# Layernorm pre-pass: moving the statistics of four node groups to ScalarE, reordering the per-group pipeline on VectorE and ScalarE, and deferring part of the slot lookups

A Trainium2 kernel in raw Bass, reviewed for correctness before it was run.

## The reference

~~~python
import numpy as np
import jax
import jax.numpy as jnp
def _softmax(x, axis=-1):
    return jax.nn.softmax(x, axis=axis)
def _gelu(x):
    return jax.nn.gelu(x, approximate=True)
def _silu(x):
    return jax.nn.silu(x)
def _sigmoid(x):
    return jax.nn.sigmoid(x)
def _layernorm(x, axis=-1, eps=1e-05):
    m = jnp.mean(x, axis=axis, keepdims=True)
    v = jnp.var(x, axis=axis, keepdims=True)
    return (x - m) / jnp.sqrt(v + eps)
def _scatter_add(tgt, idx, src, axis=0):
    return tgt.at[idx].add(src)
def _segment_sum(src, seg, n):
    return jax.ops.segment_sum(src, seg, n)
kernel_name = 'mk_gnn_resnorm_d2_gnn_r64_092025'
def setup_inputs(seed: int=0):
    np.random.seed(seed)
    _w = jnp.asarray
    def _rec_inputs():
        import jax
        import jax.numpy as jnp
        _gk = jax.random.key(seed)
        x = -0.0003713 + 1 * jax.random.normal(jax.random.fold_in(_gk, 1), (50000, 256), jnp.float32)
        src = jax.random.randint(jax.random.fold_in(_gk, 2), (12500,), 0, 50000, jnp.int32)
        dst = jnp.minimum((50000 * jax.random.uniform(jax.random.fold_in(_gk, 3), (12500,)) ** 2.0).astype(jnp.int32), 49999)
        _o = jnp.argsort(dst, stable=True)
        src = src[_o]
        dst = dst[_o]
        return (x, src, dst)
    x, src, dst = _rec_inputs()
    def _L0_gnn_setup():
        import jax, jax.numpy as jnp
        import numpy as np
        N_NODES = 50000
        N_EDGES = 25000
        H_SIZE = 256
        HEADS = 8
        HEAD_DIM = H_SIZE // HEADS
        NEG_SLOPE = 0.2
        key = jax.random.key(seed)
        k_x, k_e, k_w, k_as, k_ad, k_b = jax.random.split(key, 6)
        x = jax.random.normal(k_x, (N_NODES, H_SIZE), dtype=jnp.float32)
        edge_index = jax.random.randint(k_e, (2, N_EDGES), 0, N_NODES, dtype=jnp.int64)
        scale = 1.0 / np.sqrt(H_SIZE)
        W = jax.random.normal(k_w, (H_SIZE, HEADS, HEAD_DIM), dtype=jnp.float32) * scale
        att_src = jax.random.normal(k_as, (HEADS, HEAD_DIM), dtype=jnp.float32) * scale
        att_dst = jax.random.normal(k_ad, (HEADS, HEAD_DIM), dtype=jnp.float32) * scale
        bias = jnp.zeros((H_SIZE,), dtype=jnp.float32)
        return {'x': x, 'edge_index': edge_index, 'W': W, 'att_src': att_src, 'att_dst': att_dst, 'bias': bias}
    _L0_gnn_all = _L0_gnn_setup()
    _L0_gnn_in = {k: v for k, v in _L0_gnn_all.items() if k in ('W', 'att_src', 'att_dst', 'bias')}
    del _L0_gnn_all
    def _L1_gnn_setup():
        import jax, jax.numpy as jnp
        import numpy as np
        N_NODES = 20000
        N_EDGES = 5000
        D = 256
        N_LAYERS = 3
        BN_EPS = 1e-05
        key = jax.random.key(seed)
        ks = jax.random.split(key, 5)
        x = jax.random.normal(ks[0], (N_NODES, D), dtype=jnp.float32)
        src = jax.random.randint(ks[1], (N_EDGES,), 0, N_NODES)
        dst = jax.random.randint(ks[2], (N_EDGES,), 0, N_NODES)
        scale = 1.0 / np.sqrt(D)
        thetas = jax.random.normal(ks[3], (N_LAYERS, D, D), dtype=jnp.float32) * scale
        phis = jax.random.normal(ks[4], (N_LAYERS, D, D), dtype=jnp.float32) * scale
        gammas = jnp.ones((N_LAYERS, D), dtype=jnp.float32)
        betas = jnp.zeros((N_LAYERS, D), dtype=jnp.float32)
        return {'x': x, 'src': src, 'dst': dst, 'thetas': thetas, 'phis': phis, 'gammas': gammas, 'betas': betas}
    _L1_gnn_all = _L1_gnn_setup()
    _L1_gnn_in = {k: v for k, v in _L1_gnn_all.items() if k in ('thetas', 'phis', 'gammas', 'betas')}
    del _L1_gnn_all
    return {'x': x, 'src': src, 'dst': dst, 'L0_gnn_W': _L0_gnn_in['W'], 'L0_gnn_att_src': _L0_gnn_in['att_src'], 'L0_gnn_att_dst': _L0_gnn_in['att_dst'], 'L0_gnn_bias': _L0_gnn_in['bias'], 'L1_gnn_thetas': _L1_gnn_in['thetas'], 'L1_gnn_phis': _L1_gnn_in['phis'], 'L1_gnn_gammas': _L1_gnn_in['gammas'], 'L1_gnn_betas': _L1_gnn_in['betas']}
def reference(x, src, dst, L0_gnn_W, L0_gnn_att_src, L0_gnn_att_dst, L0_gnn_bias, L1_gnn_thetas, L1_gnn_phis, L1_gnn_gammas, L1_gnn_betas):
    import jax
    import jax.numpy as jnp
    def _L0_gnn_ref(x, edge_index, W, att_src, att_dst, bias):
        import jax, jax.numpy as jnp
        import numpy as np
        N_NODES = 50000
        N_EDGES = 25000
        H_SIZE = 256
        HEADS = 8
        HEAD_DIM = H_SIZE // HEADS
        NEG_SLOPE = 0.2
        N = x.shape[0]
        h = jnp.einsum('nf,fhd->nhd', x, W)
        a_src = jnp.sum(h * att_src, axis=-1)
        a_dst = jnp.sum(h * att_dst, axis=-1)
        src = edge_index[0]
        dst = edge_index[1]
        e = jax.nn.leaky_relu(a_src[src] + a_dst[dst], NEG_SLOPE)
        e_max = jax.ops.segment_max(e, dst, num_segments=N)
        e_exp = jnp.exp(e - e_max[dst])
        denom = jax.ops.segment_sum(e_exp, dst, num_segments=N)
        alpha = e_exp / (denom[dst] + 1e-16)
        msg = h[src] * alpha[:, :, None]
        out = jax.ops.segment_sum(msg, dst, num_segments=N)
        out = out.reshape(N, -1) + bias
        return jax.nn.relu(out)
    def _L1_gnn_ref(x, src, dst, thetas, phis, gammas, betas):
        import jax, jax.numpy as jnp
        import numpy as np
        N_NODES = 20000
        N_EDGES = 5000
        D = 256
        N_LAYERS = 3
        BN_EPS = 1e-05
        N = x.shape[0]
        for l in range(thetas.shape[0]):
            xi = x[src]
            xj = x[dst]
            e = jax.nn.relu((xj - xi) @ thetas[l].T + xi @ phis[l].T)
            agg = jax.ops.segment_max(e, src, num_segments=N)
            agg = jnp.where(agg < -1e+30, 0.0, agg)
            mu = agg.mean(axis=0)
            var = agg.var(axis=0)
            x = jax.nn.relu((agg - mu) * jax.lax.rsqrt(var + BN_EPS) * gammas[l] + betas[l])
        return x
    edge_index = jnp.stack([src, dst])
    x = _layernorm(x + _L0_gnn_ref(x, edge_index, L0_gnn_W, L0_gnn_att_src, L0_gnn_att_dst, L0_gnn_bias), axis=-1)
    x = _layernorm(x + _L1_gnn_ref(x, src, dst, L1_gnn_thetas, L1_gnn_phis, L1_gnn_gammas, L1_gnn_betas), axis=-1)
    return x
_drawn_inputs = setup_inputs
def setup_inputs(seed=0):
    import zlib
    import numpy as np
    out = dict(_drawn_inputs(seed))
    spreads = {'L0_gnn_bias': (0.0, 0.1), 'L1_gnn_gammas': (1.0, 0.2), 'L1_gnn_betas': (0.0, 0.1)}
    factors = {'L0_gnn_att_src': 2.667, 'L0_gnn_att_dst': 6.821}
    for name, (base, spread) in spreads.items():
        noise = np.random.default_rng([zlib.crc32(name.encode()), seed]).standard_normal(out[name].shape)
        drawn = base * np.exp(spread * noise) if base else spread * noise
        out[name] = jnp.asarray(drawn.astype(out[name].dtype))
    for name, factor in factors.items():
        out[name] = (out[name] * factor).astype(out[name].dtype)
    return out
~~~

## The kernel before

This version passed the check below.

Parts that the change does not touch are left out, as marked.

~~~python
from contextlib import ExitStack
import struct
import concourse.bass as bass
from concourse import mybir
from concourse.alu_op_type import AluOpType as ALU
ACT = mybir.ActivationFunctionType
AX = mybir.AxisListType
F32 = mybir.dt.float32
I32 = mybir.dt.int32
P = 128
N = 50000
E = 12500
D = 256
H = 8
HD = D // H
L = 3
G = 4
SUP = G * P
NS = -(-E // SUP)
EP = NS * SUP
NC = EP // P
EPS = 1e-5
SLOPE = 0.2
BIG = 1e30
SKIP = 65536
ZERO_SLOT = EP - 1
assert E < EP and EP < P * P and N < SKIP
MID = 25000
UP = 24872
DOWN = 57895
PAD_ID = 57384
PAD_KEY = struct.unpack("<f", struct.pack("<I", ((PAD_ID - UP) << 16) | PAD_ID))[0]
IDP = 125
IDC = E // IDP
assert IDP * IDC == E and MID - UP >= 128 and DOWN - N < SKIP // 2 + DOWN
NB = P // H
BQ = EP // NB
assert NB * BQ == EP
PR = 10
PG = N // (P * PR)
PTAIL = N - PG * P * PR
PRE_RING = 4
PRE_SORT = 4
PRE_BIG = 8
assert 0 < PTAIL <= P
DENSE_RING = 7
ROOT = 16
assert ROOT * ROOT == D
def gnn(nc, x, src, dst, w, att_src, att_dst, bias, theta_t, phi_t, gammas, betas, out):
    ctx = ExitStack()
    with ctx:
        def sem(name):
            return ctx.enter_context(nc.semaphore(name))
        def sb(name, shape, dt=F32):
            return ctx.enter_context(nc.sbuf_tensor(name, shape, dt))
        same_dram = nc.dram_tensor("same", (EP,), F32).ap()
        next_dram = nc.dram_tensor("next_same", (EP,), F32).ap()
        neg_dram = nc.dram_tensor("not_same", (EP,), F32).ap()
        end_dram = nc.dram_tensor("last_of", (EP,), F32).ap()
        slot_dram = nc.dram_tensor("slot_of", (P * (-(-N // P)), 1), I32).ap()
        score_dram = nc.dram_tensor("scores", (H, EP), F32).ap()
        alpha_dram = nc.dram_tensor("alphas", (H, EP), F32).ap()
        xd_dram = nc.dram_tensor("x_dst", (EP, D), F32).ap()
        x1_dram = nc.dram_tensor("x1", (N, D), F32).ap()
        x1s_dram = nc.dram_tensor("x1_src", (EP, D), F32).ap()
        agg_dram = [nc.dram_tensor(f"agg{l}", (EP, D), F32).ap() for l in range(L - 1)]
        big = sb("big", [P, NS * 2 * SUP])
        ARENA = 21504
        arena = sb("arena", [P, ARENA])
        def part_of(lo, n, rows=P):
            assert lo + n <= ARENA
            return arena[0:rows, lo:lo + n]
# ... lines 73 to 87 left out
        D_DST, S_SRC, D_SRC, S_DST, D_END, S_END = range(6)
        ps = ctx.enter_context(nc.psum_tensor("ps", [P, 8, 512], F32))
# ... lines 90 to 223 left out
        LISTS = 18432
# ... lines 225 to 252 left out
        MR = 3
# ... lines 254 to 266 left out
        RC = 3
# ... lines 268 to 282 left out
        FX = 4
        FT = 4
# ... lines 285 to 310 left out
        RING_USES = PG + 1 - PRE_BIG
        def pre_rows(g):
            if in_big(g):
                lo = NS * 2 * SUP - (PRE_SORT + PRE_BIG - g) * PR * D
                return big[:, lo:lo + PR * D].rearrange("p (r f) -> p r f", r=PR)
            return pre[:, ring_use(g) % PRE_RING, :, :]
        def loaded(e, g):
            if in_big(g):
                e.wait_ge(s_big_x[(g - PRE_SORT) * 2 // PRE_BIG], 16)
            else:
                e.wait_ge(s_rows_in[ring_use(g) % PRE_RING], 16 * (ring_use(g) // PRE_RING + 1))
        def all_stored(e):
            for b in range(PRE_RING):
                e.wait_ge(s_rows_stored[b], 16 * len(range(b, RING_USES, PRE_RING)))
            for k in range(PRE_BIG):
                e.wait_ge(s_big_stored[k], 16)
        def node_rows(g):
            if g == PG:
                return slice(PG * P * PR, N), PTAIL, 1
            return slice(g * P * PR, (g + 1) * P * PR), P, PR
        def setup_pool(pl):
# ... lines 332 to 346 left out
            pl.memset(mean_w[:, :], 1.0 / D).then_inc(s_const, 1)
            pl.iota(node_end.bitcast(I32), pattern=[[P * PR, PG + 1], [0, NS]], base=P * PR, channel_multiplier=0).then_inc(s_const, 1)
            pl.memset(head_of[:, :, :], 1.0).then_inc(s_const, 1)
            pl.memset(slot_fill, ZERO_SLOT).then_inc(s_const, 1)
# ... lines 351 to 363 left out
        CONST = 18
        SIGNS = 9
        def setup_sync(sp):
            for k, ids in enumerate((dst, src)):
                sp.dma_start(ids_i[0:IDP, k, :], ids[0:E].rearrange("(p q) -> p q", q=IDC)).then_inc(s_ids, 16)
            sp.dma_start(rbias[:, :], bias.partition_broadcast(P)).then_inc(s_bias, 16)
            sp.dma_start(w_sb[:, :, :], w.rearrange("(k p) n -> p k n", p=P)).then_inc(s_params, 16)
            sp.dma_start(att[:, 0, :], att_src.partition_broadcast(P)).then_inc(s_params, 16)
            sp.dma_start(att[:, 1, :], att_dst.partition_broadcast(P)).then_inc(s_params, 16)
            with nc.allow_non_contiguous_dma(reason="small"):
                sp.dma_start(bias_t[:, :], bias.rearrange("(j p) -> p j", p=P)).then_inc(s_params, 16)
                for t, a in enumerate((gammas, betas)):
                    sp.dma_start(gb[:, t, :, :], a).then_inc(s_params, 16)
            sp.wait_ge(s_const, CONST)
            sp.dma_start(slot_dram.rearrange("(p r) c -> p (r c)", p=P), slot_fill).then_inc(s_slot_init, 16)
        PARAMS = 6 * 16
# ... lines 380 to 399 left out
        ROW_PIECES = {0: (1, 0, 4), 1: (1, 4, 7), 2: (1, 7, 10), 4: (2, 0, 4), 5: (2, 4, 7), 6: (2, 7, 10), 8: (3, 0, 4), 9: (3, 4, 7), 10: (3, 7, 10)}
        turned_keys = [bank[5][:, 0:2 * P], bank[6][:, 0:2 * P]]
        def sort_dve(v):
# ... lines 403 to 414 left out
            def flip_partition(k):
                nonlocal n
                v.tensor_scalar(sort_buf[cur], sort_buf[cur], sign_col[:, k:k + 1], None, ALU.mult).then_inc(s_sort, 1)
                n += 1
                done()
# ... lines 420 to 492 left out
        SORT_MARKS, SORTED = sort_sizes()
# ... lines 494 to 502 left out
        def lists_dve(v):
# ... lines 504 to 522 left out
            s(v.tensor_tensor(cont, ext[:, :, 1:P + 2], ext[:, :, 0:P + 1], ALU.is_equal))
            v.scalar_tensor_tensor(end_id, cont[:, :, 1:P + 1], float(SKIP), ext[:, :, 1:P + 1], ALU.mult, ALU.add).then_inc(s_lists, 1)
            v.tensor_scalar(s_mask[:, 0, :], cont[:, 1, 0:P], BIG, -BIG, ALU.mult, ALU.add).then_inc(s_masks, 1)
            v.tensor_scalar(s_mask[:, 1, :], cont[:, 1, 1:P + 1], -1.0, 1.0, ALU.mult, ALU.add).then_inc(s_masks, 1)
            v.wait_ge(s_lists_turned, 6)
            quad = bank[0].rearrange("p (i q) -> p i q", q=P)
            v.tensor_scalar(idx[:, D_DST:S_SRC + 1, :], quad[:, 0:2, 0:NC], -1.0, float(N - 1), ALU.add, ALU.min).then_inc(s_idx, 1)
            v.tensor_scalar(idx[:, D_SRC:S_DST + 1, :], quad[:, 2:4, 0:NC], float(N - 1), None, ALU.min).then_inc(s_idx, 1)
            v.tensor_scalar(idx[:, D_END:S_END + 1, :], bank[1].rearrange("p (i q) -> p i q", q=P)[:, 0:2, 0:NC], -1.0, None, ALU.add).then_inc(s_idx, 1)
        def lists_pe(pe):
            pe.wait_ge(s_const, CONST)
# ... lines 534 to 567 left out
                ins.then_inc(s_weights, 1)
                v.wait_ge(s_weights, n)
            for a in range(2):
                for k in range(2):
                    s(v.tensor_tensor(watt, w_sb[:, k, :], att[:, a, :], ALU.mult))
                    s(v.tensor_reduce(v_att[:, a, k, :], watt.rearrange("p (h d) -> p h d", h=H), AX.X, ALU.add))
        def first_pe(pe):
            pe.wait_ge(s_const, 3)
            pe.wait_ge(s_decoded, 8)
            pe.transpose(bank[4][0:1, 0:P], ext[:, 1, 1:2], ident[:, :]).then_inc(s_first_turned, 1)
        def first_dve(v):
            n = 0
            def s(ins):
                nonlocal n
                n += 1
                ins.then_inc(s_first, 1)
                v.wait_ge(s_first, n)
            v.wait_ge(s_const, CONST)
            s(v.tensor_copy(node_end, node_end.bitcast(I32)))
            v.wait_ge(s_first_turned, 1)
            s(v.tensor_copy(tile_first[:, :], bank[4][0:1, 0:P].rearrange("p (t g) -> p t g", g=G)[:, 0:NS, 0]))
            s(v.tensor_tensor(node_end, node_end, tile_first[:, :].unsqueeze(1).to_broadcast([1, PG + 1, NS]), ALU.is_ge))
            s(v.tensor_reduce(tiles_f[:, :], node_end, AX.X, ALU.add))
            s(v.tensor_scalar(tiles_needed[:, :], tiles_f[:, :], 1.0, None, ALU.add))
        SLOTS_EARLY = 11
        SLOTS_STEPS = 7
        def slot_lookup(pl, c, signal):
            pl.indirect_dma_start(slot[:, c:c + 1], None, slot_dram[:, :],
                                  bass.IndirectOffsetOnAxis(ap=idx[:, S_DST, c:c + 1], axis=0)).then_inc(signal, 16)
        def slots_pool(pl):
            pl.wait_ge(s_idx, 3)
            pl.wait_ge(s_slot_init, 16)
            for c in range(NC):
                pl.indirect_dma_start(slot_dram[:, :], bass.IndirectOffsetOnAxis(ap=idx[:, S_END, c:c + 1], axis=0),
                                      slot_of_pos[:, c:c + 1], None, bounds_check=N - 1, oob_is_err=False).then_inc(s_slot_put, 16)
            pl.wait_ge(s_slot_put, 16 * NC)
            for c in range(SLOTS_EARLY * G):
                slot_lookup(pl, c, s_slot_got)
        def pre_load(a, use):
            g = group_at(use)
            rows, p, r = node_rows(g)
            b, u = use % PRE_RING, use // PRE_RING
            if u:
                a.wait_ge(s_rows_stored[b], 16 * u)
            a.dma_start(pre[0:p, b, 0:r, :], x[rows, :].rearrange("(p r) f -> p r f", r=r)).then_inc(s_rows_in[b], 16)
        def big_load_sync(sp):
            n = PRE_BIG // 2
            for i in range(2):
                lo = NS * 2 * SUP - (2 - i) * n * PR * D
                first = (PRE_SORT + i * n) * P * PR
                sp.dma_start(big[:, lo:lo + n * PR * D].rearrange("p (k q) -> p k q", k=n),
                             x[first:first + n * P * PR, :].rearrange("(k p r) f -> p k (r f)", p=P, r=PR)).then_inc(s_big_x[i], 16)
        def pre_store(a, g):
            rows, p, r = node_rows(g)
            stored = s_big_stored[g - PRE_SORT] if in_big(g) else s_rows_stored[ring_use(g) % PRE_RING]
            a.wait_ge(s_pre_normed, g + 1)
            a.dma_start(x1_dram[rows, :].rearrange("(p r) f -> p r f", r=r), pre_rows(g)[0:p, 0:r, :]).then_inc(stored, 16)
        def row_bias_dve(v):
            v.wait_ge(s_bias, 16)
            v.tensor_scalar(rbias[:, :], rbias[:, :], 0.0, None, ALU.max).then_inc(s_rbias, 1)
            v.wait_ge(s_rbias, 1)
        def rows_add(v, g, lo, hi):
# ... lines 630 to 633 left out
        def rows_sum_act(a, g):
            if g > 1:
                a.wait_ge(s_row_squares, g - 1)
            for n in range(PR):
                a.wait_ge(s_row_sum, PR * g + n + 1)
                a.activation(row_unused[:, n, :], pre_rows(g)[:, n, :], ACT.Copy, accum_out=row_sum[:, n:n + 1]).then_inc(s_row_ready, 1)
            a.wait_ge(s_row_ready, PR * (g + 1))
            a.activation(row_mean[:, g, :], row_sum[:, :], ACT.Copy, scale=-1.0 / D).then_inc(s_row_mean, 1)
        def rows_square_act(a, g):
            a.wait_ge(s_row_mean, g + 1)
            for n in range(PR):
                m = a.activation(row_unused[:, n, :], pre_rows(g)[:, n, :], ACT.Square, bias=row_mean[:, g, n:n + 1],
                                 accum_out=row_var[:, g, n:n + 1])
            m.then_inc(s_row_squares, 1)
            a.wait_ge(s_row_squares, g + 1)
            if g > 1:
                a.wait_ge(s_pre_newton, 5 * (g - 1))
            a.activation(std[:, g % 2, :], row_var[:, g, :], ACT.Sqrt, scale=1.0 / D, bias=eps_b[:, :]).then_inc(s_pre_std, 1)
        def rows_finish(v, g):
            d, i = step[:, :], inv[:, g % PRE_RING, :]
            v.wait_ge(s_pre_std, g + 1)
            v.reciprocal(i, std[:, g % 2, :]).then_inc(s_pre_newton, 1)
            v.tensor_scalar(d, row_var[:, g, :], 1.0 / D, EPS, ALU.mult, ALU.add).then_inc(s_pre_newton, 1)
            v.wait_ge(s_pre_newton, 5 * g + 2)
            v.tensor_tensor(d, d, i, ALU.mult).then_inc(s_pre_newton, 1)
            v.wait_ge(s_pre_newton, 5 * g + 3)
            v.scalar_tensor_tensor(d, d, -0.5, i, ALU.mult, ALU.mult).then_inc(s_pre_newton, 1)
            v.wait_ge(s_pre_newton, 5 * g + 4)
            v.scalar_tensor_tensor(i, d, 1.5, i, ALU.add, ALU.mult).then_inc(s_pre_newton, 1)
            v.wait_ge(s_pre_newton, 5 * g + 5)
            v.tensor_tensor(shift[:, g % PRE_RING, :], row_mean[:, g, :], i, ALU.mult).then_inc(s_pre_shift, 2)
        def newtons(g):
            return 5 * g if g <= PRE_SORT else 5 * PRE_SORT + 4 * (g - PRE_SORT)
        def rbias_dve(v):
            v.wait_ge(s_bias, 16)
        def rbias_dve(v):
            v.wait_ge(s_rbias, 1)
            v.tensor_copy(rbias_ps, rbias[:, :]).then_inc(s_rbias, 1)
            v.wait_ge(s_rbias, 2)
        def pre_stats(v, g):
            rows, p, r = node_rows(g)
            e, c = g % 2, g - PRE_SORT
            y = pre_rows(g)[0:p, 0:r, :]
            loaded(v, g)
            v.tensor_tensor(y, y, rbias_ps[0:p, :].unsqueeze(1).to_broadcast([p, r, D]), ALU.add).then_inc(s_pre_sum, 1)
            v.wait_ge(s_pre_sum, c + 1)
            for n in range(r):
                m = v.bn_stats(stat[0:p, e, n, :], y[:, n, :])
            m.then_inc(s_pre_stat, 1)
            v.wait_ge(s_pre_stat, c + 1)
            if g > 1:
                v.wait_ge(s_pre_std, g - 1)
            for n in range(r):
                m = v.bn_aggr(mv[0:p, e, n, :], stat[0:p, e, n, :])
            m.then_inc(s_pre_mv, 1)
        def pre_std(a, g):
            rows, p, r = node_rows(g)
            e = g % 2
            a.wait_ge(s_pre_mv, g - PRE_SORT + 1)
            a.wait_ge(s_pre_newton, newtons(g - 1))
            a.activation(std[0:p, e, 0:r], mv[0:p, e, 0:r, 1], ACT.Sqrt, bias=eps_b[0:p, :]).then_inc(s_pre_std, 1)
        def pre_finish(v, g):
            rows, p, r = node_rows(g)
            b, e = g % PRE_RING, g % 2
            near, off, d = recip_ps[0:p, 0:r], offset_ps[0:p, 0:r], step[0:p, 0:r]
            v.wait_ge(s_pre_std, g + 1)
            if g >= PRE_RING:
                v.wait_ge(s_pre_normed, g - PRE_RING + 1)
            v.reciprocal(near, std[0:p, e, 0:r]).then_inc(s_pre_newton, 1)
            v.wait_ge(s_pre_newton, newtons(g) + 1)
            v.scalar_tensor_tensor(d, mv[0:p, e, 0:r, 1], EPS, near, ALU.add, ALU.mult).then_inc(s_pre_newton, 1)
            v.scalar_tensor_tensor(off, mv[0:p, e, 0:r, 0], -1.0, near, ALU.mult, ALU.mult).then_inc(s_pre_newton, 1)
            v.wait_ge(s_pre_newton, newtons(g) + 2)
            v.scalar_tensor_tensor(d, d, -0.5, near, ALU.mult, ALU.mult).then_inc(s_pre_newton, 1)
            v.wait_ge(s_pre_newton, newtons(g) + 4)
            v.scalar_tensor_tensor(inv[0:p, b, 0:r], d, 1.5, near, ALU.add, ALU.mult).then_inc(s_pre_shift, 1)
            v.scalar_tensor_tensor(shift[0:p, b, 0:r], d, 1.5, off, ALU.add, ALU.mult).then_inc(s_pre_shift, 1)
        def pre_norm(a, g):
            rows, p, r = node_rows(g)
            b = g % PRE_RING
            a.wait_ge(s_pre_shift, 2 * g + 2)
            for n in range(r):
                o = pre_rows(g)[0:p, n, :]
                m = a.activation(o, o, ACT.Identity, scale=inv[0:p, b, n:n + 1], bias=shift[0:p, b, n:n + 1])
            m.then_inc(s_pre_normed, 1)
        def gat_pool(pl):
            pl.wait_ge(s_idx, 3)
            pl.wait_ge(s_first_turned, 1)
            for t in range(NS):
                par = t % 2
                if t > 1:
                    pl.wait_ge(s_row_turned, 4 * (t - 1))
                    pl.wait_ge(s_xd_stored[par], 16 * (t // 2))
                for a, k, got in ((1, D_DST, s_dst_got), (0, D_SRC, s_src_got)):
                    for g in range(G):
                        pl.indirect_dma_start(rows_in[:, par, a, g, :], None, x[:, :],
                                              bass.IndirectOffsetOnAxis(ap=idx[:, k, t * G + g:t * G + g + 1], axis=0)).then_inc(got[par], 16)
        def gat_pe(pe):
# ... lines 732 to 769 left out
        def gat_keep_h(a, t):
# ... lines 771 to 774 left out
            for j in range(2):
                a.wait_ge(s_h_done, 2 * t + j + 1)
                a.activation(h_big[:, t, j, :], bank[5 + j], ACT.Identity, bias=bias_t[:, j:j + 1]).then_inc(s_h_kept, 1)
        def gat_score(v, t):
            par = t % 2
# ... lines 780 to 886 left out
        MSG_IN = 2 * 16
        def msg_dve(v):
            v.wait_ge(s_h_kept, 2 * NS)
            def sums(t):
# ... lines 891 to 899 left out
                else:
                    v.wait_ge(s_rows_stored[0], 16 * len(range(0, RING_USES, PRE_RING)))
                for j in range(2):
                    v.tensor_tensor_scan(num[:, par, j, :], same_b[:, b, :], al_ps[par][:, j, :],
                                         num[:, 1 - par, j, SUP - 1:SUP] if t else 0.0, ALU.mult, ALU.add).then_inc(s_num, 1)
            def rows(t):
                par = t % 2
                v.wait_ge(s_num_turned, t + 1)
                if t > 1:
                    v.wait_ge(s_x1_squares, G * (t - 1))
                for n in range(G):
                    v.scalar_tensor_tensor(x1_big[:, t, n, :], bank[n // 2][:, (n % 2) * D:(n % 2 + 1) * D], 0.0, xd[:, t % MR, n, :],
                                           ALU.max, ALU.add, accum_out=sum1[:, par, n:n + 1]).then_inc(s_x1_sum, 1)
                v.wait_ge(s_x1_sum, G * (t + 1))
                v.tensor_scalar(mean1[:, par, :], sum1[:, par, :], -1.0 / (D * ROOT), None, ALU.mult).then_inc(s_x1_mean, 1)
            def finish(t):
                par = t % 2
# ... lines 917 to 920 left out
                if t:
                    v.wait_ge(s_x1_shift, 2 * t)
                v.reciprocal(near, std1[:, par, :]).then_inc(s_x1_newton, 1)
                v.wait_ge(s_x1_newton, 4 * t + 1)
                v.scalar_tensor_tensor(d, var1[:, par, :], EPS, near, ALU.add, ALU.mult).then_inc(s_x1_newton, 1)
                v.scalar_tensor_tensor(off, mean1[:, par, :], float(ROOT), near, ALU.mult, ALU.mult).then_inc(s_x1_newton, 1)
                v.wait_ge(s_x1_newton, 4 * t + 2)
                v.scalar_tensor_tensor(d, d, -0.5, near, ALU.mult, ALU.mult).then_inc(s_x1_newton, 1)
                v.wait_ge(s_x1_newton, 4 * t + 4)
                v.scalar_tensor_tensor(inv1[:, par, :], d, 1.5, near, ALU.add, ALU.mult).then_inc(s_x1_shift, 1)
                v.scalar_tensor_tensor(shift1[:, par, :], d, 1.5, off, ALU.add, ALU.mult).then_inc(s_x1_shift, 1)
            in_steps([(3, finish), (0, sums), (1, rows)], NS)
        def msg_pe(pe):
            pe.wait_ge(s_h_kept, 2 * NS)
            pe.wait_ge(s_const, CONST)
            def alphas(t):
                pe.wait_ge(s_al_in[t % MR], 16 * (t // MR + 1))
                if t == 1:
                    pe.wait_ge(s_pre_shift, 2 * (PG + 1))
                if t > 1:
                    pe.wait_ge(s_num, 2 * (t - 1))
# ... lines 942 to 954 left out
        def msg_act(a):
            def stds(t):
# ... lines 957 to 960 left out
                for n in range(G):
                    a.activation(sq1[:, n, :], x1_big[:, t, n, :], ACT.Square, scale=1.0 / ROOT, bias=mean1[:, par, n:n + 1],
                                 accum_out=var1[:, par, n:n + 1]).then_inc(s_x1_squares, 1)
                a.wait_ge(s_x1_squares, G * (t + 1))
                a.activation(std1[:, par, :], var1[:, par, :], ACT.Sqrt, bias=eps_b[:, :]).then_inc(s_x1_std, 1)
            def normed(t):
                par = t % 2
# ... lines 968 to 973 left out
        def x1_pool(pl):
            all_stored(pl)
            for t in range(NS):
                pl.wait_ge(s_x1_normed, t + 1)
                for g in range(G):
                    pl.indirect_dma_start(x1_dram[:, :], bass.IndirectOffsetOnAxis(ap=idx[:, D_END, t * G + g:t * G + g + 1], axis=0),
                                          x1_big[:, t, g, :], None, bounds_check=N - 1, oob_is_err=False).then_inc(s_x1_put, 16)
            pl.wait_ge(s_x1_put, 16 * NC)
        def theta_sync(sp):
# ... lines 983 to 1001 left out
        def conv_sync(sp, l):
# ... lines 1003 to 1014 left out
            for s in range(first, NS + 3):
                if l < L - 1 and 0 <= s - 3:
                    store(s - 3)
                if s < (NS + 2 if l < L - 1 else NS):
                    masks(s)
            if l < L - 1:
                for par in range(2):
                    sp.wait_ge(s_agg_stored[par], 16 * tiles_before(par, l + 1, 0))
                sp.sem_inc(s_agg_ready, 1)
            if l == 0:
                for b in range(RC):
                    sp.wait_ge(s_x1s_stored[b], 16 * len(range(b, NS, RC)))
                sp.sem_inc(s_x1s_ready, 1)
        def first_pool(pl):
            for t in range(NS):
                b = t % RC
                if t >= RC:
                    pl.wait_ge(s_x1s_stored[b], 16 * (t // RC))
                    pl.wait_ge(s_conv_turned, turns_before(0, t - RC + 1))
                for a, k, got in ((1, S_DST, s_far_got), (0, S_SRC, s_near_got)):
                    for g in range(G):
                        pl.indirect_dma_start(conv_in[:, b, a, g, :], None, x1_dram[:, :],
                                              bass.IndirectOffsetOnAxis(ap=idx[:, k, t * G + g:t * G + g + 1], axis=0)).then_inc(got[b], 16)
        def later_pool(pl, l):
            pl.wait_ge(s_agg_ready, l)
            if l == 1:
                pl.wait_ge(s_x1s_ready, 1)
                pl.wait_ge(s_slot_got, 16 * G * SLOTS_EARLY)
            for t in range(NS):
                b = t % RC
                if l == 1:
                    for k in range(2):
                        if t == SLOTS_EARLY + k * SLOTS_STEPS:
                            pl.wait_ge(s_slot_late[k], 16 * G * SLOTS_STEPS)
                    for c in range(3 * t + min(t, 2), min(3 * t + min(t, 1) + 4, G * (NS - SLOTS_EARLY))):
                        slot_lookup(pl, SLOTS_EARLY * G + c, s_slot_late[c // (G * SLOTS_STEPS)])
                pl.wait_ge(s_conv_turned, turns_before(l, max(t - RC + 1, 0)))
                for g in range(G):
                    pl.indirect_dma_start(conv_in[:, b, 1, g, :], None, agg_dram[l - 1][:, :],
                                          bass.IndirectOffsetOnAxis(ap=slot[:, t * G + g:t * G + g + 1], axis=0)).then_inc(s_far_got[b], 16)
        def conv_pe(pe, l):
            if l == 0:
                pe.wait_ge(s_phi, L)
                pe.wait_ge(s_x1_sum, G * NS)
            def turn(t):
                b = t % RC
                pe.wait_ge(s_far_got[b], 64 * (ring_before(b, l, t) + 1))
                for n in range(4 if l == 0 else 2):
                    a, j = 1 - n // 2, n % 2
                    if n == 2:
# ... lines 1065 to 1071 left out
            def far(t):
                tl, par = l * NS + t, t % 2
                for j in range(2):
# ... lines 1075 to 1079 left out
                    m.then_inc(s_far_done, 1)
            def near(t):
                tl, par = l * NS + t, t % 2
                for j in range(2):
# ... lines 1084 to 1092 left out
            def products(t):
                far(t)
                if l == 0 or t:
                    near(t)
            def rows(t):
                tl = l * NS + t
                pe.wait_ge(s_conv_ends, 2 * tl + 2)
# ... lines 1100 to 1109 left out
        def conv_act(a, l):
            if l:
                a.wait_ge(s_bn_ready, l)
            def keep(t):
# ... lines 1114 to 1126 left out
                else:
                    for j in range(2):
                        a.activation(near_t[:, par, j, :], half(j, t), ACT.Relu, scale=bn_scale[:, j:j + 1], bias=bn_shift[:, j:j + 1]).then_inc(s_near_kept, 1)
                    for j in range(2):
                        a.wait_ge(s_conv_turned, turns_before(l, t) + j + 1)
                        a.activation(far_t[:, par, j, :], turn_bank[j], ACT.Relu, scale=bn_scale[:, j:j + 1], bias=bn_shift[:, j:j + 1]).then_inc(s_conv_kept, 1)
            def squares(t):
                tl = l * NS + t
                for j in range(2):
                    a.wait_ge(s_conv_ends, 2 * tl + j + 1)
                    if tl or j:
                        a.wait_ge(s_conv_squared, 2 * tl + j)
                    a.activation(sq, half(j, t), ACT.Square, accum_out=part[:, 1, j, t:t + 1]).then_inc(s_conv_squared, 1)
            def keep_rows(t):
                tl, par = l * NS + t, t % 2
# ... lines 1142 to 1147 left out
        def conv_dve(v, l):
            for t in range(NS):
# ... lines 1150 to 1159 left out
                for j in range(2):
                    v.wait_ge(s_conv_summed, 2 * tl + j + 1)
                    v.scalar_tensor_tensor(half(j, t), near_bank[j], 0.0, mask_n[:, tl % 2, :], ALU.max, ALU.mult,
                                           accum_out=part[:, 0, j, t:t + 1]).then_inc(s_conv_ends, 1)
                v.wait_ge(s_conv_ends, 2 * tl + 2)
        BN_STEPS = 12
# ... lines 1166 to 1188 left out
        def norm_act(a, l):
            a.wait_ge(s_bn_var, l + 1)
            a.activation(bn[:, 3, :], bn[:, 2, :], ACT.Sqrt, bias=eps_b[:, :]).then_inc(s_bn_std, 1)
        def last_state_dve(v):
            v.tensor_scalar(cvec[:, :], bn_shift[:, :], 0.0, None, ALU.max).then_inc(s_c_steps, 1)
            v.wait_ge(s_c_steps, 1)
            for j in range(2):
                v.wait_ge(s_c_turned, j)
                v.tensor_scalar(cmat[:, :], ones[:, 0:P], cvec[:, j:j + 1], None, ALU.mult).then_inc(s_c_steps, 1)
                v.wait_ge(s_c_steps, 2 + j)
            v.wait_ge(s_c_turned, 2)
# ... lines 1200 to 1202 left out
            v.wait_ge(s_c_steps, 5)
            v.tensor_scalar(cmean[:, 1:2], cmean[:, 0:1], -1.0 / D, None, ALU.mult).then_inc(s_c_steps, 1)
            v.wait_ge(s_c_steps, 6)
            v.tensor_scalar(c_ps, c_rows[:, :], cmean[:, 1:2], None, ALU.add).then_inc(s_c_steps, 1)
            v.tensor_scalar(cvec[:, :], cvec[:, :], cmean[:, 1:2], None, ALU.add).then_inc(s_c_steps, 1)
            v.wait_ge(s_c_steps, 8)
        def last_state_pe(pe):
# ... lines 1210 to 1218 left out
        def final_act(a):
            a.wait_ge(s_bn_ready, L)
            for t in range(NS):
                if t >= FT:
                    a.wait_ge(s_fin_turned, t - FT + 1)
                for j in range(2):
                    a.activation(fin_t[:, t % FT, j, :], half(j, t), ACT.Relu, scale=bn_scale[:, j:j + 1], bias=bn_shift[:, j:j + 1]).then_inc(s_state, 1)
        def final_pe(pe):
            def mean(t):
                par = t % 2
                pe.wait_ge(s_state, 2 * t + 2)
# ... lines 1230 to 1259 left out
        def final_pool(pl):
            pl.sem_inc(s_fin_progress, 1)
            def put(t):
                pl.wait_ge(s_fin_sum, t + 1)
                for g in range(G):
                    pl.indirect_dma_start(x1_dram[:, :], bass.IndirectOffsetOnAxis(ap=idx[:, S_END, t * G + g:t * G + g + 1], axis=0),
                                          x1_big[:, t, g, :], None, bounds_check=N - 1, oob_is_err=False).then_inc(s_fin_put[t % 2], 16)
            def landed(t):
                pl.wait_ge(s_fin_put[t % 2], 64 * (t // 2 + 1))
                pl.sem_inc(s_fin_progress, 1)
            in_steps([(0, put), (1, landed)], NS)
        def ring_uses(b, count=PG + 1):
            return (len(range(b, RING_USES, PRE_RING)) if b < PRE_RING else 0) + len(range(b, count, DENSE_RING))
        def dense_sync(sp):
            def load(g):
# ... lines 1275 to 1280 left out
                sp.wait_ge(s_fin_progress, sp.value_load(tiles_needed[0:1, g:g + 1], min_val=1, max_val=NS + 1))
                sp.dma_start(y_tile[0:p, b, 0:r, :], x1_dram[rows, :].rearrange("(p r) f -> p r f", r=r)).then_inc(s_rows_in[b], 16)
            def store(g):
                rows, p, r = node_rows(g)
                b = g % DENSE_RING
                sp.wait_ge(s_dense_normed, g + 1)
                sp.dma_start(out[rows, :].rearrange("(p r) f -> p r f", r=r), y_tile[0:p, b, 0:r, :]).then_inc(s_rows_stored[b], 16)
            in_steps([(DENSE_RING - 1, store), (0, load)], PG + 1)
            for b in range(DENSE_RING):
                sp.wait_ge(s_rows_stored[b], 16 * ring_uses(b))
        def dense_dve(v):
# ... lines 1292 to 1297 left out
            def normed(g):
# ... lines 1299 to 1301 left out
                v.wait_ge(s_dense_std, g + 1)
                v.reciprocal(i, std[0:p, g % 2, 0:r]).then_inc(s_dense_newton, 1)
                v.wait_ge(s_dense_newton, 4 * g + 1)
                v.scalar_tensor_tensor(d, i, -0.5, i, ALU.mult, ALU.mult).then_inc(s_dense_newton, 1)
                v.wait_ge(s_dense_newton, 4 * g + 2)
                v.scalar_tensor_tensor(d, var, EPS, d, ALU.add, ALU.mult).then_inc(s_dense_newton, 1)
                v.wait_ge(s_dense_newton, 4 * g + 3)
                v.scalar_tensor_tensor(inv_ps[0:p, g % 2, 0:r], d, 1.5, i, ALU.add, ALU.mult).then_inc(s_dense_newton, 1)
# ... lines 1310 to 1312 left out
        def dense_act(a):
            for g in range(PG + 1):
# ... lines 1315 to 1325 left out
                if g > 1:
                    a.wait_ge(s_dense_newton, 4 * (g - 1))
                a.activation(std[0:p, g % 2, 0:r], msq[0:p, b, 0:r], ACT.Sqrt, bias=eps_b[0:p, :]).then_inc(s_dense_std, 1)
        EARLY = PRE_SORT + NS
        @block.sync
# ... lines 1331 to 1353 left out
            x1_pool(pool)
            first_pool(pool)
            for l in range(1, L):
                later_pool(pool, l)
            final_pool(pool)
        @block.scalar
        def _(act):
            act.wait_ge(s_ids, 32)
            for use in range(PRE_SORT):
                pre_load(act, use)
            act.wait_ge(s_const, CONST)
            def pre_turnover(g):
                pre_norm(act, g)
                pre_store(act, g)
                if not in_big(g) and ring_use(g) and ring_use(g) - 1 + PRE_RING < RING_USES:
                    pre_load(act, ring_use(g) - 1 + PRE_RING)
            rows_sum_act(act, 0)
            rows_square_act(act, 0)
            for g in range(1, PRE_SORT):
                rows_sum_act(act, g)
                pre_turnover(g - 1)
                rows_square_act(act, g)
            pre_turnover(PRE_SORT - 1)
            act.wait_ge(s_params, PARAMS)
            for s in range(NS + 2):
                if s < NS:
                    gat_keep(act, s)
                if 1 <= s <= NS:
                    gat_keep_h(act, s - 1)
                    pre_std(act, PRE_SORT + s - 1)
                if 2 <= s:
                    pre_turnover(PRE_SORT + s - 2)
            for g in range(EARLY, PG + 1):
                if g == EARLY + 2:
                    soft_exp_act(act)
                pre_std(act, g)
                pre_turnover(g)
            msg_act(act)
            for l in range(L):
                conv_act(act, l)
                norm_act(act, l)
            final_act(act)
            dense_act(act)
        @block.vector
        def _(dve):
            keys_dve(dve)
            row_bias_dve(dve)
            sort_dve(dve)
            lists_dve(dve)
            rows_finish(dve, PRE_SORT - 1)
            rbias_dve(dve)
            weights_dve(dve)
            first_dve(dve)
            for t in range(NS):
                gat_score(dve, t)
                if t:
                    pre_finish(dve, PRE_SORT + t - 1)
                pre_stats(dve, PRE_SORT + t)
            g = EARLY
            soft_flags_dve(dve)
            soft_rows_dve(dve)
            def one_group():
                nonlocal g
                pre_finish(dve, g - 1)
                pre_stats(dve, g)
                g += 1
            soft_max_1(dve)
            one_group()
            soft_max_2(dve)
            one_group()
            soft_max_3(dve)
            one_group()
            soft_sum_1(dve)
            one_group()
            soft_sum_2(dve)
            one_group()
            soft_sum_3(dve)
            while g <= PG:
                one_group()
            pre_finish(dve, PG)
            theta_dve(dve)
            msg_dve(dve)
            for l in range(L):
                conv_dve(dve, l)
                norm_dve(dve, l)
            last_state_dve(dve)
            final_dve(dve)
            dense_dve(dve)
        @block.tensor
        def _(pe):
# ... lines 1444 to 1467 left out
def kernel(x, src, dst, L0_gnn_W, L0_gnn_att_src, L0_gnn_att_dst, L0_gnn_bias,
# ... lines 1469 to 1475 left out
    args = [nc.dram_tensor(name, a.shape, mybir.dt.from_np(a.dtype), kind="ExternalInput").ap() for name, a in arrays.items()]
    out = nc.dram_tensor("out", (N, D), F32, kind="ExternalOutput").ap()
# ... lines 1478 to 1481 left out
~~~

## The change

The change takes load off VectorE during the softmax phase. For four node groups VectorE only adds the bias with a running row sum, and ScalarE computes the squared deviations into idle PSUM banks in place of `bn_stats`/`bn_aggr`. Both engines' group loops are skewed by one, so VectorE starts the statistics of group g before finishing group g-1, and ScalarE takes the square root of g before normalising g-1. On the Pool queue only 12 slot lookups stay in `slots_pool`; the other 32 of the early set are issued at the start of layer 1.

~~~diff
--- before.py
+++ after.py
@@ -588,8 +588,9 @@
             s(v.tensor_copy(tile_first[:, :], bank[4][0:1, 0:P].rearrange("p (t g) -> p t g", g=G)[:, 0:NS, 0]))
             s(v.tensor_tensor(node_end, node_end, tile_first[:, :].unsqueeze(1).to_broadcast([1, PG + 1, NS]), ALU.is_ge))
             s(v.tensor_reduce(tiles_f[:, :], node_end, AX.X, ALU.add))
             s(v.tensor_scalar(tiles_needed[:, :], tiles_f[:, :], 1.0, None, ALU.add))
+        SLOTS_TAIL = 3
         SLOTS_EARLY = 11
         SLOTS_STEPS = 7
         def slot_lookup(pl, c, signal):
             pl.indirect_dma_start(slot[:, c:c + 1], None, slot_dram[:, :],
@@ -600,9 +601,9 @@
             for c in range(NC):
                 pl.indirect_dma_start(slot_dram[:, :], bass.IndirectOffsetOnAxis(ap=idx[:, S_END, c:c + 1], axis=0),
                                       slot_of_pos[:, c:c + 1], None, bounds_check=N - 1, oob_is_err=False).then_inc(s_slot_put, 16)
             pl.wait_ge(s_slot_put, 16 * NC)
-            for c in range(SLOTS_EARLY * G):
+            for c in range(SLOTS_TAIL * G):
                 slot_lookup(pl, c, s_slot_got)
         def pre_load(a, use):
             g = group_at(use)
             rows, p, r = node_rows(g)
@@ -664,13 +665,41 @@
             v.tensor_tensor(shift[:, g % PRE_RING, :], row_mean[:, g, :], i, ALU.mult).then_inc(s_pre_shift, 2)
         def newtons(g):
             return 5 * g if g <= PRE_SORT else 5 * PRE_SORT + 4 * (g - PRE_SORT)
         def rbias_dve(v):
-            v.wait_ge(s_bias, 16)
-        def rbias_dve(v):
             v.wait_ge(s_rbias, 1)
             v.tensor_copy(rbias_ps, rbias[:, :]).then_inc(s_rbias, 1)
             v.wait_ge(s_rbias, 2)
+        ACT_GROUPS = (PRE_SORT + NS, PRE_SORT + NS + 2, PRE_SORT + NS + 4, PRE_SORT + NS + 6)
+        assert len(ACT_GROUPS) <= PRE_SORT and ACT_GROUPS[-1] < PG
+        unused_bank = (0, 1, 2, 3, 6)
+        def mean_and_var(g):
+            rows, p, r = node_rows(g)
+            if g in ACT_GROUPS:
+                k = ACT_GROUPS.index(g)
+                return row_mean[:, k, :], row_var[:, k, :], float(ROOT)
+            return mv[0:p, g % 2, 0:r, 0], mv[0:p, g % 2, 0:r, 1], -1.0
+        def pre_sums(v, g):
+            mean, var, scale = mean_and_var(g)
+            c = g - PRE_SORT
+            y = pre_rows(g)
+            loaded(v, g)
+            for n in range(PR):
+                m = v.scalar_tensor_tensor(y[:, n, :], y[:, n, :], 0.0, rbias_ps, ALU.add, ALU.add, accum_out=row_sum[:, n:n + 1])
+                if n == 0:
+                    m.then_inc(s_pre_sum, 1)
+            m.then_inc(s_pre_stat, 1)
+            v.wait_ge(s_pre_stat, c + 1)
+            v.tensor_scalar(mean, row_sum[:, :], -1.0 / (D * ROOT), None, ALU.mult).then_inc(s_pre_mv, 1)
+        def pre_squares(a, g):
+            mean, var, scale = mean_and_var(g)
+            k = ACT_GROUPS.index(g)
+            a.wait_ge(s_pre_mv, g - PRE_SORT + 1)
+            for n in range(PR):
+                m = a.activation(bank[unused_bank[n // 2]][:, (n % 2) * D:(n % 2 + 1) * D], pre_rows(g)[:, n, :], ACT.Square,
+                                 scale=1.0 / ROOT, bias=mean[:, n:n + 1], accum_out=var[:, n:n + 1])
+            m.then_inc(s_row_squares, 1)
+            a.wait_ge(s_row_squares, PRE_SORT + k + 1)
         def pre_stats(v, g):
             rows, p, r = node_rows(g)
             e, c = g % 2, g - PRE_SORT
             y = pre_rows(g)[0:p, 0:r, :]
@@ -688,22 +717,24 @@
             m.then_inc(s_pre_mv, 1)
         def pre_std(a, g):
             rows, p, r = node_rows(g)
             e = g % 2
+            mean, var, scale = mean_and_var(g)
             a.wait_ge(s_pre_mv, g - PRE_SORT + 1)
             a.wait_ge(s_pre_newton, newtons(g - 1))
-            a.activation(std[0:p, e, 0:r], mv[0:p, e, 0:r, 1], ACT.Sqrt, bias=eps_b[0:p, :]).then_inc(s_pre_std, 1)
+            a.activation(std[0:p, e, 0:r], var, ACT.Sqrt, bias=eps_b[0:p, :]).then_inc(s_pre_std, 1)
         def pre_finish(v, g):
             rows, p, r = node_rows(g)
             b, e = g % PRE_RING, g % 2
             near, off, d = recip_ps[0:p, 0:r], offset_ps[0:p, 0:r], step[0:p, 0:r]
+            mean, var, scale = mean_and_var(g)
             v.wait_ge(s_pre_std, g + 1)
             if g >= PRE_RING:
                 v.wait_ge(s_pre_normed, g - PRE_RING + 1)
             v.reciprocal(near, std[0:p, e, 0:r]).then_inc(s_pre_newton, 1)
             v.wait_ge(s_pre_newton, newtons(g) + 1)
-            v.scalar_tensor_tensor(d, mv[0:p, e, 0:r, 1], EPS, near, ALU.add, ALU.mult).then_inc(s_pre_newton, 1)
-            v.scalar_tensor_tensor(off, mv[0:p, e, 0:r, 0], -1.0, near, ALU.mult, ALU.mult).then_inc(s_pre_newton, 1)
+            v.scalar_tensor_tensor(d, var, EPS, near, ALU.add, ALU.mult).then_inc(s_pre_newton, 1)
+            v.scalar_tensor_tensor(off, mean, scale, near, ALU.mult, ALU.mult).then_inc(s_pre_newton, 1)
             v.wait_ge(s_pre_newton, newtons(g) + 2)
             v.scalar_tensor_tensor(d, d, -0.5, near, ALU.mult, ALU.mult).then_inc(s_pre_newton, 1)
             v.wait_ge(s_pre_newton, newtons(g) + 4)
             v.scalar_tensor_tensor(inv[0:p, b, 0:r], d, 1.5, near, ALU.add, ALU.mult).then_inc(s_pre_shift, 1)
@@ -1035,8 +1066,11 @@
                     for g in range(G):
                         pl.indirect_dma_start(conv_in[:, b, a, g, :], None, x1_dram[:, :],
                                               bass.IndirectOffsetOnAxis(ap=idx[:, k, t * G + g:t * G + g + 1], axis=0)).then_inc(got[b], 16)
         def later_pool(pl, l):
+            if l == 1:
+                for c in range(SLOTS_TAIL * G, SLOTS_EARLY * G):
+                    slot_lookup(pl, c, s_slot_got)
             pl.wait_ge(s_agg_ready, l)
             if l == 1:
                 pl.wait_ge(s_x1s_ready, 1)
                 pl.wait_ge(s_slot_got, 16 * G * SLOTS_EARLY)
@@ -1374,21 +1408,24 @@
                 pre_turnover(g - 1)
                 rows_square_act(act, g)
             pre_turnover(PRE_SORT - 1)
             act.wait_ge(s_params, PARAMS)
-            for s in range(NS + 2):
+            for s in range(NS + 1):
                 if s < NS:
                     gat_keep(act, s)
                 if 1 <= s <= NS:
                     gat_keep_h(act, s - 1)
                     pre_std(act, PRE_SORT + s - 1)
-                if 2 <= s:
+                if 2 <= s <= NS:
                     pre_turnover(PRE_SORT + s - 2)
             for g in range(EARLY, PG + 1):
                 if g == EARLY + 2:
                     soft_exp_act(act)
+                if g in ACT_GROUPS:
+                    pre_squares(act, g)
                 pre_std(act, g)
-                pre_turnover(g)
+                pre_turnover(g - 1)
+            pre_turnover(PG)
             msg_act(act)
             for l in range(L):
                 conv_act(act, l)
                 norm_act(act, l)
@@ -1413,10 +1450,13 @@
             soft_flags_dve(dve)
             soft_rows_dve(dve)
             def one_group():
                 nonlocal g
+                if g in ACT_GROUPS:
+                    pre_sums(dve, g)
+                else:
+                    pre_stats(dve, g)
                 pre_finish(dve, g - 1)
-                pre_stats(dve, g)
                 g += 1
             soft_max_1(dve)
             one_group()
             soft_max_2(dve)
~~~

## The check

The check is the build for the chip, then a run in the instruction-level simulator with its race detector on. The run must end, and the outputs must be finite and agree with the reference within bounds. The ways it can end:

A. it passes
B. a data race: two accesses to the same memory (SBUF, PSUM or DRAM) that nothing orders, a PSUM bank conflict among them
C. a semaphore race: a wait that different increments can meet, or an increment or clear that is not ordered with a wait and can change what the wait sees
D. deadlock or hang: instructions wait on each other for ever, whether the build finds the cycle, the simulator stops, or the run times out
E. NaN or inf turns up in an output or on the way
F. wrong values: finite, but they differ from the reference by more than the check allows
G. a read of memory that was never written or still holds another tile's data, or an access out of bounds
H. the build refuses the kernel: no space, an operand or instruction that the hardware rules do not allow, or a check of the builder such as low-precision accumulation
I. the chip stops the program with an error

## The review, before the run

Numbers: NS = 25, PG = 39, EARLY = 29, `ACT_GROUPS` = (29, 31, 33, 35).

**Counts.**
- `pre_sums` increments `s_pre_sum`, `s_pre_stat` and `s_pre_mv` once each, as `pre_stats` does, so `c + 1` still matches.
- `s_row_squares` is 4 after the sort groups, and `PRE_SORT + k + 1` waits for 5 to 8. Safe.
- `s_pre_newton` still gains 4 per `pre_finish`. Safe.
- `s_slot_got` receives 12 + 32 = 44 increments of 16, which is 704, the value awaited before first use. Columns 12..43 of `slot` were already live over this whole span, so nothing can alias them. Safe.

**Deadlock.**
- `pre_stats(g)` needs the load issued in `pre_turnover(g-3)`. That needs `pre_finish(g-3)`, two steps earlier on VectorE. Safe.
- `pre_finish(g-1)` needs `pre_std(g-1)`, which ScalarE reaches before `pre_turnover(g-2)`. Safe.
- `soft_exp_act` at g = 31 comes after `pre_turnover(29)`. VectorE needs nothing later from ScalarE before `soft_sum_1`. No cycle found in the code shown.

**Numerics.**
- mean is stored as -mu/16, and Square with scale 1/16 accumulates the variance directly.
- `off` multiplies the stored mean by 16, giving -mu·near, the same as the other branch's -1.0. Correct.

**Buffers.**
- `mv[g % 2]` is rewritten by `pre_stats(g)` after `pre_finish(g-2)` on VectorE and behind `v.wait_ge(s_pre_std, g - 1)`. Safe.
- `row_mean` and `row_var` have four slots, last used in the sort phase. Safe unless hidden allocations alias them.
- `std[e]` is protected by `newtons(g - 1)`. Safe.

**Scratch banks 0–3 and 6.**
- ScalarE's own reads in `gat_keep` and `gat_keep_h` have completed, because `pre_store(27)` waits on `s_pre_normed`.
- Bank 6 at `alphas(1)` appears covered by `s_pre_shift >= 80`.
- Banks 0 and 1 are written by PE after `s_num`, which follows `pre_finish(39)`. The tuple avoids 4, 5 and 7.
- PE's softmax banks are not shown, so some risk remains.

**Least trusted: the tail of the VectorE loop.** `near = recip_ps[...]` is one buffer shared by every group. The last reader in `pre_finish(g)` is `v.scalar_tensor_tensor(inv[0:p, b, 0:r], d, 1.5, near, ...)`. Nothing in the function waits for that read.

Previously `pre_stats(g+1)` always stood between two finishes, and its own-engine waits (`s_pre_sum`, `s_pre_stat`) retired the read. In the loop from `EARLY` on, ScalarE's `pre_std(g+1)` also followed `pre_turnover(g)`, which waits on `s_pre_shift`.

Now `one_group` at g = 39 runs `pre_stats(39)` and then `pre_finish(38)`. The trailing `pre_finish(dve, PG)` follows at once. Its waits before `v.reciprocal(near, ...)` are:
- `s_pre_std >= 40`. ScalarE's `pre_std(39)` now runs before `pre_turnover(38)` and requires only `s_pre_newton >= 156`, the end of `pre_finish(37)`.
- `s_pre_normed >= 36`, which is group 35.

Neither covers the `inv` read of group 38. The reciprocal of group 39 writes `recip_ps[0:80, 0:1]`, inside the 128×10 region that instruction reads. This is a write after read on one engine with no semaphore between them.

The kernel itself treats such pairs as needing a wait. The sibling `finish(t)` has `if t: v.wait_ge(s_x1_shift, 2 * t)` before its reciprocal, and its tail steps also run back to back. `squares` waits on its own `s_conv_squared` before rewriting `sq`. The Trainium skill's VectorE page likewise says that the drain between operations does not by itself make a same-engine hazard safe; its measured cases are read-after-write.

The values would probably come out right in program order. The detector is the danger.

Chances: A 0.30, B 0.59, C 0.02, D 0.03, E 0.01, F 0.02, G 0.01, H 0.02, I 0.00.
Forecast: B

## The result

The version failed with a data race.

~~~text
RaceCondition: Single-core race (core 0)
WRITE(ps) without proper synchronization with prior op READ(ps) which is DVE instruction #1274, but this WRITE is only synchronized with DVE instructions through #1273.
Prior Instruction I-10141 : DVE TensorScalarPtr wait:S[pre_newton]>=160 out=[dt.float32@inv_set+20:[[40, 128], [1, 10]]] in=[dt.float32@step_set:[[10, 128], [1, 10]], 1.5, dt.float32@ps_set+3600:[[4096, 128], [1, 10]]] op0=AluOpType.add reverse0=False op1=AluOpType.mult reverse1=False apply_transpose=False is_tensor_scalar_addr=False is_scalar_tensor_tensor=True is_tensor_tensor_scan=False negate_second_output=False  update:S[pre_shift]++1
Current Instruction I-10145 : DVE Reciprocal wait:S[pre_normed]>=36 out=[dt.float32@ps_set+3600:[[4096, 80], [1, 1]]] in=[dt.float32@std_set+10:[[20, 80], [1, 1]]]  update:S[pre_newton]++1
~~~

## The repair

A later version passed the same check. Against the failing version:

~~~diff
--- before.py
+++ after.py
@@ -721,18 +721,20 @@
             mean, var, scale = mean_and_var(g)
             a.wait_ge(s_pre_mv, g - PRE_SORT + 1)
             a.wait_ge(s_pre_newton, newtons(g - 1))
             a.activation(std[0:p, e, 0:r], var, ACT.Sqrt, bias=eps_b[0:p, :]).then_inc(s_pre_std, 1)
         def pre_finish(v, g):
             rows, p, r = node_rows(g)
             b, e = g % PRE_RING, g % 2
             near, off, d = recip_ps[0:p, 0:r], offset_ps[0:p, 0:r], step[0:p, 0:r]
             mean, var, scale = mean_and_var(g)
+            if g == PG:
+                v.wait_ge(s_pre_shift, 2 * g)
             v.wait_ge(s_pre_std, g + 1)
             if g >= PRE_RING:
                 v.wait_ge(s_pre_normed, g - PRE_RING + 1)
             v.reciprocal(near, std[0:p, e, 0:r]).then_inc(s_pre_newton, 1)
             v.wait_ge(s_pre_newton, newtons(g) + 1)
             v.scalar_tensor_tensor(d, var, EPS, near, ALU.add, ALU.mult).then_inc(s_pre_newton, 1)
             v.scalar_tensor_tensor(off, mean, scale, near, ALU.mult, ALU.mult).then_inc(s_pre_newton, 1)
             v.wait_ge(s_pre_newton, newtons(g) + 2)
             v.scalar_tensor_tensor(d, d, -0.5, near, ALU.mult, ALU.mult).then_inc(s_pre_newton, 1)
~~~

## Why

The race is on `near`, the slice of `recip_ps` in PSUM that every call of `pre_finish` shares. In the tool's message both instructions touch `ps_set+3600`.

**Identifying the two instructions.** For g = 38, `newtons(38)` is 5·4 + 4·34 = 156, and the final wait is `newtons(g) + 4` = 160. The prior operation carries `wait:S[pre_newton]>=160` and writes `inv_set+20`, which is ring slot 38 % 4 = 2 at 10 columns each. It is the line `v.scalar_tensor_tensor(inv[0:p, b, 0:r], d, 1.5, near, ALU.add, ALU.mult)` of group 38.

The current operation writes 80 partitions by 1 column, which is PTAIL = 50000 − 39·1280 = 80. It reads `std_set+10`, the odd slot, and waits for `S[pre_normed]>=36`, which is 39 − 4 + 1. It is `v.reciprocal(near, std[0:p, e, 0:r])` of group 39.

**Order on VectorE.** The last `one_group` has g = 39. It now runs `pre_stats(39)` and then `pre_finish(38)`, and `pre_finish(dve, PG)` follows directly. The wait for 160 showed that VectorE's instructions up to the second write of `d` were complete, which agrees with "through #1273". The `inv` line is #1274. It signals `s_pre_shift`, and nothing between it and the reciprocal waits for that signal.

**What was lost.** Two separate orderings existed before the change.
- `one_group` ran `pre_finish(38)` before `pre_stats(39)`. The waits of `pre_stats(39)` on `s_pre_sum` and `s_pre_stat` came after the `inv` read.
- ScalarE ran `pre_turnover(38)` before `pre_std(39)`. `pre_norm(38)` waits for `s_pre_shift` at 2·38 + 2 = 78, so `s_pre_std >= 40` followed the read.

The first is removed by the swap inside `one_group`, the second by `pre_turnover(g - 1)` after `pre_std(act, g)`. After the change `pre_std(39)` waits for `s_pre_mv` at 36, which `pre_stats(39)` signals ahead of `pre_finish(38)`, and for `s_pre_newton` at `newtons(38)` = 156. The wait on `s_pre_normed >= 36` reaches group 35 only.

**Why only the last group.** In earlier trips `pre_stats(g + 1)` or `pre_sums(g + 1)` stands between `pre_finish(g - 1)` and `pre_finish(g)`. Both wait on their own VectorE semaphores after the older `inv` read. Only the trailing call has no statistics step between it and the `pre_finish` before it.

**The repair.** It consists of two lines, `if g == PG:` and `v.wait_ge(s_pre_shift, 2 * g)`. The value is 78. Groups 0 to 3 give 8 increments in `rows_finish`, and groups 4 to 38 give two each, 70 in all. At that point 78 is the highest count that has been issued, so the wait can pass only when both the `inv` and the `shift` instructions of group 38 are complete. That puts a real dependency between the read and the write, so it cures the fault. The wait is on work that VectorE issued earlier, so it cannot block for ever.

The rest of the change was kept: the `ACT_GROUPS` statistics, the scratch banks, the deferred lookups and the skewed order. Since the repaired version passed, none of these had to be undone; the skewed order had removed both orderings and needed this wait in their place.

**Not settled.** The run stopped at this race, so no output of the failing version is known. Whether restoring only one of the two lost orderings would also have satisfied the checker was not run.

## On a chip

Harm on a chip is not shown and looks unlikely. The VectorE page of the Trainium skill measures stale data for a read right after a write with no semaphore, and reports that one intervening VectorE operation removes it; here the order is write after read, and the `shift` instruction stands between the two. No page measures this write-after-read case, so the missing wait is a broken guarantee rather than a demonstrated corruption.

## The review in hindsight

The forecast was right and named the exact pair: the `inv` read of group 38 and the reciprocal of group 39.

The deciding step was the list of waits before `v.reciprocal(near, ...)`, each given a number. `s_pre_std >= 40` was traced back through ScalarE's new order to `s_pre_newton >= 156`, and `s_pre_normed >= 36` was tied to group 35. That showed that neither reaches the last read of `near`.

Two further steps made it firm. The review followed the loop out to its tail, where `pre_finish(dve, PG)` has no statistics step before it, and it compared the sibling `finish(t)`, which already carries `v.wait_ge(s_x1_shift, 2 * t)` before its reciprocal. The repair adds the same kind of wait.

The review left out that `pre_std(39)` also waits for `s_pre_mv >= 36`, but `pre_stats(39)` signals that before `pre_finish(38)`, so the conclusion stands; no other flaw in the reasoning shows in the result. The 0.30 left on A fits the doubt it stated, since the skill page's measured cases are read-after-write.

## What to carry to other kernels

When the stages of a software pipeline are reordered, list for every shared scratch buffer which wait used to retire its last reader, and check that this wait still stands before the next write. Work out the prologue and the epilogue separately: the steady state can stay ordered by a neighbouring stage's waits while the trailing call has no such neighbour. The race detector asks for this ordering within an engine such as VectorE too, and for a write after a read. Reordering a second engine can remove an indirect ordering at the same time, so trace each cross-engine wait back to the count it really guarantees.
